# A change to a kernel

A Trainium2 kernel in raw Bass for eight cores. Each change is traced through the code before it is run; then its result is given, and at the end why.

## The inputs

From the reference program:

~~~python
kernel_name = 'mk_prb_d1_jaxref_2048_6486e7'
def setup_inputs(seed: int = 0):
    np.random.seed(seed)
    _w = jnp.asarray
    def _L0_attn_setup():
        import jax, jax.numpy as jnp
        import numpy as np
        D_MODEL = 2048
        NUM_HEADS = 16
        NUM_GROUPS = 4
        HEAD_DIM = D_MODEL // NUM_HEADS
        ROPE_THETA = 10000.0
        def apply_rope(x):
            B, S, H, Dh = x.shape
            inv_freq = 1.0 / ROPE_THETA ** (jnp.arange(0, Dh, 2, dtype=jnp.float32) / Dh)
            pos = jnp.arange(S, dtype=jnp.float32)
            ang = pos[:, None] * inv_freq[None, :]
            cos = jnp.cos(ang)[None, :, None, :]
            sin = jnp.sin(ang)[None, :, None, :]
            x1 = x[..., 0::2]
            x2 = x[..., 1::2]
            r1 = x1 * cos - x2 * sin
            r2 = x1 * sin + x2 * cos
            return jnp.stack([r1, r2], axis=-1).reshape(B, S, H, Dh)
        key = jax.random.key(seed)
        kx, kq, kk, kv, ko = jax.random.split(key, 5)
        B, S = (4, 4096)
        x = jax.random.normal(kx, (B, S, D_MODEL), dtype=jnp.float32)
        init = 0.02
        Wq = jax.random.normal(kq, (D_MODEL, D_MODEL), dtype=jnp.float32) * init
        Wk = jax.random.normal(kk, (D_MODEL, D_MODEL), dtype=jnp.float32) * init
        Wv = jax.random.normal(kv, (D_MODEL, D_MODEL), dtype=jnp.float32) * init
        Wo = jax.random.normal(ko, (D_MODEL, D_MODEL), dtype=jnp.float32) * init
        return {'x': x, 'Wq': Wq, 'Wk': Wk, 'Wv': Wv, 'Wo': Wo}
    _L0_attn_in = _L0_attn_setup()
    def _L0_ffn_setup():
        import jax, jax.numpy as jnp
        import numpy as np
        DIM = 2048
        HID = 5632
        ZERO_POINT = 128.0
        def _qlinear(x, wq, scale):
            W = (wq.astype(jnp.float32) - ZERO_POINT) * scale[:, None]
            return jnp.einsum('bsd,hd->bsh', x, W)
        key = jax.random.key(seed)
        ks = jax.random.split(key, 7)
        B, S = (4, 2048)
        sg = jax.random.uniform(ks[1], (HID,)) * (0.02 / np.sqrt(DIM)) + 0.0001
        su = jax.random.uniform(ks[3], (HID,)) * (0.02 / np.sqrt(DIM)) + 0.0001
        sd = jax.random.uniform(ks[5], (DIM,)) * (0.02 / np.sqrt(HID)) + 0.0001
        return {'x': jax.random.normal(ks[0], (B, S, DIM), dtype=jnp.float32), 'wq_gate': jax.random.randint(ks[2], (HID, DIM), 0, 256, dtype=jnp.int32), 's_gate': sg, 'wq_up': jax.random.randint(ks[4], (HID, DIM), 0, 256, dtype=jnp.int32), 's_up': su, 'wq_down': jax.random.randint(ks[6], (DIM, HID), 0, 256, dtype=jnp.int32), 's_down': sd}
    _L0_ffn_in = _L0_ffn_setup()
    _d = {
        "L0_attn_x": _L0_attn_in["x"],
        "L0_attn_Wq": _L0_attn_in["Wq"],
        "L0_attn_Wk": _L0_attn_in["Wk"],
        "L0_attn_Wv": _L0_attn_in["Wv"],
        "L0_attn_Wo": _L0_attn_in["Wo"],
        "L0_ffn_wq_gate": _L0_ffn_in["wq_gate"],
        "L0_ffn_s_gate": _L0_ffn_in["s_gate"],
        "L0_ffn_wq_up": _L0_ffn_in["wq_up"],
        "L0_ffn_s_up": _L0_ffn_in["s_up"],
        "L0_ffn_wq_down": _L0_ffn_in["wq_down"],
        "L0_ffn_s_down": _L0_ffn_in["s_down"],
    }
    _x0 = _d["L0_attn_x"]
    _d["L0_attn_x"] = jax.random.normal(jax.random.fold_in(jax.random.key(seed), 1), (2, 8192, 2048), dtype=_x0.dtype)
    del _x0
    return _d
~~~

## The kernel

This version passes the check below. Parts that the changes do not touch are left out, as marked.

~~~python
import numpy as np
import contextlib
import ml_dtypes
import concourse.bass as bass
import concourse.mybir as mybir
from concourse.bass_utils import run_bass_kernel_spmd
F32 = mybir.dt.float32
BF16 = mybir.dt.bfloat16
U8 = mybir.dt.uint8
AF = mybir.ActivationFunctionType
ALU = mybir.AluOpType
AX = mybir.AxisListType
D = 2048
HID = 5632
NH = 16
T = 2048
CH = 1024
NCH = 2
NGRP = CH // 8
NBAT = NGRP // 4
PERM = [(h % 4) * 4 + h // 4 for h in range(NH)]
RSQ = 0.08838834764831845
EPS = 1e-5
SHIFT = -8.0
KB = 1024
GP = (7, 7, 8)
GOFF = (0, 7, 14)
EARLY = 4
X1A, X2B, DAB, S1, SA, SB, S2 = range(7)
D1, D7, D2, D5, D6 = range(5)
class Unit:
    def __init__(self, kind, c, u, i, nj):
        self.kind = kind
        self.c = c
        self.u = u
        self.i = i
        self.nj = nj
        self.ct = -1
        self.mat = self.pr = self.g = self.j = self.op = 0
        self.ld = 0
# ... lines 41 to 44 left out
    ct = 0
    def unit(kind, c, nj):
        un = Unit(kind, c, len(units), n[kind], nj)
        n[kind] += 1
        units.append(un)
        queue = (kind in ("qkv", "wo"), un.u % 2)
        loaded[queue] = loaded.get(queue, 0) + 1
        un.ld = loaded[queue]
        return un
# ... lines 54 to 73 left out
def build_program():
    nc = bass.Bass("TRN2", target_bir_lowering=False)
    dx = nc.dram_tensor("x", [T, D], F32, kind="ExternalInput").ap()
    dwq = nc.dram_tensor("wq", [8, 128, 4096], BF16, kind="ExternalInput").ap()
    dwk = nc.dram_tensor("wk", [8, 128, 4096], BF16, kind="ExternalInput").ap()
    dwv = nc.dram_tensor("wv", [8, 128, 4096], BF16, kind="ExternalInput").ap()
    dwo = nc.dram_tensor("wo", [8, 128, 4096], BF16, kind="ExternalInput").ap()
    dwg = nc.dram_tensor("wg", [22, 128, 4096], U8, kind="ExternalInput").ap()
    dwu = nc.dram_tensor("wu", [22, 128, 4096], U8, kind="ExternalInput").ap()
    dwd = nc.dram_tensor("wd", [8, 128, 11264], U8, kind="ExternalInput").ap()
    dsg = nc.dram_tensor("sg", [44, 128], F32, kind="ExternalInput").ap()
    dsu = nc.dram_tensor("su", [44, 128], F32, kind="ExternalInput").ap()
    dsd = nc.dram_tensor("sd", [16, 128], F32, kind="ExternalInput").ap()
    deye = nc.dram_tensor("eye", [128, 128], F32, kind="ExternalInput").ap()
    dmskt = nc.dram_tensor("mskt", [128, 512], BF16, kind="ExternalInput").ap()
    dy = nc.dram_tensor("y", [T, D], F32, kind="ExternalOutput").ap()
    scr = nc.dram_tensor("scr", [NCH, 8, 128, 2048], F32).ap()
    xnd = nc.dram_tensor("xnd", [CH, D], BF16).ap()
    BASE = 17408
    names = {}
    def at(name, shape, dt, o):
        k = names[name] = names.get(name, 0) + 1
        return nc.alloc_sbuf_tensor_at(f"{name}_{k}", shape, dt, offset=BASE + int(o))
    X7 = at("X7", [128, 7 * 4096], BF16, 0)
    R1, R2, R3 = 56 * KB, 88 * KB, 120 * KB
    Kb = at("Kb", [128, 16384], BF16, R1)
    AT = [at("att", [128, 512], BF16, R1 + 28 * KB + 1024 * k) for k in range(4)]
    YT = [at("yt", [128, 1024], BF16, R1 + 28 * KB + 2048 * k) for k in range(2)]
    xbuf = [at("xbuf", [128, 2048], F32, R1 + 8 * KB * k) for k in range(4)]
    Qb = at("Qb", [128, 16384], BF16, R2)
    xn_b = [at("xn_b", [128, 2048], BF16, R2 + 4 * KB * k) for k in range(4)]
    TX = [at("TX", [128, 8192], BF16, o) for o in (R2 + 16 * KB, R3 + 16 * KB)]
    ACTP = [at("actp", [128, 3584], BF16, (R1 if j < 4 else R2) + 7 * KB * (j % 4)) for j in range(8)]
    Vb = at("Vb", [128, 16384], BF16, R3)
    xb1 = [at("xb1", [128, 2048], F32, R3 + 8 * KB * k) for k in range(2)]
    xn1 = [at("xn1", [128, 2048], BF16, R3 + 16 * KB + 4 * KB * k) for k in range(2)]
    asum = at("asum", [128, 12288], BF16, R3)
    ASUM = {SB: 0, SA: 4096, DAB: 8192}
    ST = [at("st", [128, 2048], F32, R3 + 8 * KB * k) for k in range(2)]
    STW = [at("stw", [128, 2048], F32, o) for o in (R3 + 24 * KB, 194 * KB)]
    RAW = [at("raw", [128, 4096], BF16, (152 + 8 * k) * KB) for k in range(2)]
    DF = [at("wdf", [128, 5120], BF16, (168 + 10 * k) * KB) for k in range(2)]
    SNAP = [at("snap", [128, 512], F32, (188 + 2 * k) * KB) for k in range(3)]
    EB = [at("e_b", [128, 512], BF16, 194 * KB + 1024 * k) for k in range(4)]
    G = at("gate", [128, 2048], BF16, 194 * KB)
    TMP = at("acttmp", [128, 1024], BF16, 198 * KB)
    VT = [at("vt", [128, 576], BF16, 200 * KB + 1152 * k) for k in range(3)]
    OT = [at("outT", [128, 2048], BF16, (194 + 4 * k) * KB) for k in range(2)]
    m = 200 * KB + 3 * 1152
    def ata(name, shape, dt, nbytes):
        nonlocal m
        m = (m + 63) // 64 * 64
        t = at(name, shape, dt, m)
        m += nbytes
        return t
# ... lines 129 to 133 left out
    suT = ata("suT", [128, 44], F32, 192)
# ... lines 135 to 145 left out
    p0 = nc.alloc_psum_tensor("p0", [128, 512], F32)
    p1 = nc.alloc_psum_tensor("p1", [128, 512], F32)
    p2 = nc.alloc_psum_tensor("p2", [128, 512], F32)
    p3 = nc.alloc_psum_tensor("p3", [128, 512], F32)
    ps = nc.alloc_psum_tensor("ps", [128, 2048], F32)
    BA, BB, BC, BF = p0[:], p1[:], p2[:], p3[:]
    def sideb(k):
        return ps[:].bitcast(BF16)[:, k * 1024:(k + 1) * 1024]
    stx = contextlib.ExitStack()
    def sem(name):
        return stx.enter_context(nc.semaphore(name))
# ... lines 157 to 162 left out
    s_xt = sem("s_xt")
    s_raw = [sem(f"s_raw{k}") for k in range(2)]
    s_r8 = [sem(f"s_r8{k}") for k in range(2)]
    s_do = [sem(f"s_do{k}") for k in range(2)]
    s_acc = [sem(f"s_acc{k}") for k in range(2)]
    s_scr = [sem(f"s_scr{k}") for k in range(2)]
    s_vt = [sem(f"s_vt{k}") for k in range(3)]
    s_at = [sem(f"s_at{k}") for k in range(4)]
# ... lines 171 to 185 left out
    p_prod = sem("p_prod")
    v_df = sem("v_df")
    a_ct = sem("a_ct")
    a_sn = sem("a_sn")
    v_c = sem("v_c")
    a_qe = sem("a_qe")
    a_we = sem("a_we")
    a_g = sem("a_g")
    v_a = sem("v_a")
    v_as = sem("v_as")
# ... lines 196 to 206 left out
    v_at = sem("v_at")
    DST = [Qb, Kb, Vb]
    DW = [dwq, dwk, dwv]
    UNITS = schedule()
    PER = len(UNITS) // NCH
    QKV = 24
    EF0 = QKV
    WO0 = QKV + 2 * EARLY
    FZ0 = PER - 8
    TILES = (0, 4, 1, 5, 2, 6, 3, 7)
    SC_AT = (2, 4, 6, 7)
    AV_AT = {4: (1, 3, 5, 6), 5: (1, 3, 5, 6, 7)}
    AV_N = (4, 5, 4, 5, 4, 5, 5)
    AV_0 = (0, 4, 9, 13, 18, 22, 27)
    def batch(n):
        return n // 2 + 16 * (n % 2)
    def scores_of(un, m):
        if un.kind == "qkv" and un.mat == 2 and m in SC_AT:
            return 4 * un.pr + SC_AT.index(m)
        return None
    def av_of(un, m):
        k = un.u - un.c * PER - EF0
        if 0 <= k < len(AV_N) and m in AV_AT[AV_N[k]]:
            return AV_0[k] + AV_AT[AV_N[k]].index(m)
        return None
    def view(t, off, dims):
        row = t[:].ap[0][0]
        return bass.AP(t, off, [[row, 128]] + dims)
    def operand(un, name, j):
        if un.kind in ("qkv", "gate", "up"):
            return X7[:, (name * 8 + j) * 512:(name * 8 + j + 1) * 512]
        if un.kind == "wo":
            if name in ASUM:
                return asum[:, ASUM[name] + j * 512:ASUM[name] + (j + 1) * 512]
            return quarter(name)[:, j]
        return act(name, j)
    def quarter(name):
        o = {X1A: 0, S2: 64, S1: 8192, X2B: 8192 + 64}[name]
        return view(Qb, o, [[8, 8], [128, 64], [1, 8]])
    def act(name, j):
        return ACTP[j][:, name * 512:(name + 1) * 512]
    def block(un, k, j):
        o = (k * un.nj + j) * 128
        return RAW[un.u % 2][:, o:o + 128]
    def diff(un, k, j):
        o = (k * un.nj + j) * 128
        return DF[un.u % 2][:, o:o + 128]
    def qkv_dst(un, b, tb):
        ob = 2 * un.pr + b
        slot = PERM[ob] if un.mat == 0 else ob
        return DST[un.mat][:].rearrange("p (g s i) -> p g s i", s=NH, i=8)[:, tb * 64:(tb + 1) * 64, slot, :]
    def by8(ap):
        return ap.rearrange("p (g i) -> p g i", i=8)
    def issue_x(e, k, half):
        if k >= 4:
            e.wait_ge(a_xn, 2 * (k - 3))
        rows = TILES[k] * 128 + 64 * half
        e.dma_start(xbuf[k % 4][64 * half:64 * half + 64, :], dx[rows:rows + 64, :]).then_inc(s_x[k % 4], 16)
    def sync_program(e):
        def load_raw(un):
            u = un.u
            if u >= 2:
                e.wait_ge(v_df, 2 * (u - 2) + 2)
                e.wait_ge(p_prod, 7 * (u - 2) + 2)
            src = DW[un.mat][un.pr] if un.kind == "qkv" else dwo[un.op]
            e.dma_start(RAW[u % 2][:], src).then_inc(s_raw[u % 2], 16)
        def turn_v(c, n):
            t = NBAT * c + n
            if n >= 3:
                e.wait_ge(p_av, t - 2)
            else:
                e.wait_ge(v_one, c + 1)
            b = batch(n)
            e.dma_start_transpose(view(VT[n % 3], 0, [[144, 4], [1, 128]]),
                                  Vb[:, b * 512:(b + 1) * 512]).then_inc(s_vt[n % 3], 16)
        def turn_a(c, n):
            e.wait_ge(a_at, NBAT * c + n + 1)
            b = batch(n)
            e.dma_start_transpose(view(Qb, b * 512, [[128, 4], [1, 128]]), AT[n % 4][:]).then_inc(s_at[n % 4], 16)
        def store_partial(un):
            k = un.op % 2
            e.wait_ge(a_we, 2 * un.i + 2)
            e.wait_ge(v_c, 5 * un.u + 5)
            e.dma_start(scr[un.c, un.op], STW[k][:]).then_inc(s_do[k], 16)
        def load_last(un):
            k = un.op % 2
            e.wait_ge(s_acc[0], 16 * 8 * (un.c + 1))
            e.wait_ge(s_acc[1], 16 * 8 * (un.c + 1))
            if un.op >= 2:
                e.wait_ge(v_f, 4 * (un.i - 1))
            e.dma_start(ST[k][:], scr[un.c, un.op]).then_inc(s_scr[k], 16)
        def turn_rows():
            e.wait_ge(p_prod, 7 * FZ0)
            e.wait_ge(s_xn[0], 16 * 4)
            e.wait_ge(s_xn[1], 16 * 4)
            e.wait_ge(s_do[0], 16 * 4)
            for t, o, r, q in ((X7, X1A * 4096, 0, 0), (TX[1], 0, 512, 0), (X7, X2B * 4096, 512, 1024),
                               (TX[1], 4096, 0, 1024)):
                e.dma_start_transpose(view(t, o, [[512, 8], [1, 512]]), xnd[r:r + 512, q:q + 1024]).then_inc(s_xt, 16)
        for c in range(NCH):
# ... lines 307 to 319 left out
            for n in range(3):
                turn_v(c, n)
            for n in range(NBAT):
                if n == 28:
                    load_raw(UNITS[base + WO0])
                turn_a(c, n)
                if n + 3 < NBAT:
                    turn_v(c, n + 3)
            load_raw(UNITS[base + WO0 + 1])
            for k in range(8):
                if k + 2 < 8:
                    load_raw(UNITS[base + WO0 + k + 2])
# ... lines 332 to 342 left out
    def gpsimd_program(e):
# ... lines 344 to 348 left out
        def load_row(i):
            if i >= 2:
                e.wait_ge(a_xn, 2 * (8 + i - 1))
            rows = CH + 128 * i
            e.dma_start(xb1[i % 2][:], dx[rows:rows + 128, :]).then_inc(s_x1[i % 2], 16)
        def store_row(i):
            e.wait_ge(a_xn, 2 * (8 + i + 1))
            e.dma_start(xnd[128 * i:128 * i + 128, :], xn1[i % 2][:]).then_inc(s_xn[i % 2], 16)
        def copy_rows(k):
            e.dma_start(dy[128 * k:128 * k + 128, :], dx[128 * k:128 * k + 128, :]).then_inc(s_yx, 16)
        def load_raw(un):
            u = un.u
            e.wait_ge(v_df, 2 * (u - 2) + 2)
            e.wait_ge(p_prod, 7 * (u - 2) + 2)
            if un.kind == "gate":
                src = dwg[GOFF[un.g] + un.j]
            elif un.kind == "up":
                src = dwu[GOFF[un.g] + un.j]
            else:
                src = dwd[un.op][:, GOFF[un.g] * 512:(GOFF[un.g] + un.nj) * 512]
            e.dma_start(RAW[u % 2][:, 0:un.nj * 512], src).then_inc(s_r8[u % 2], 16)
        def add_partial(un):
            k = un.op % 2
            e.wait_ge(a_f, 4 * un.i + 4)
            if un.op == 0 and un.g == 0:
                e.wait_ge(s_do[0], 16 * 4 * (un.c + 1))
                e.wait_ge(s_do[1], 16 * 4 * (un.c + 1))
            if un.op == 0 and un.g == 1:
                e.wait_ge(s_acc[0], 16 * (8 * un.c + 4))
                e.wait_ge(s_acc[1], 16 * (8 * un.c + 4))
            e.dma_start(scr[un.c, un.op], ST[k][:], accum_op=ALU.add).then_inc(s_acc[k], 16)
        def add_out(un):
            if un.c == 0 and un.op == 0:
                e.wait_ge(s_yx, 16 * 16)
            for h in range(2):
                e.wait_ge(a_yt, 2 * un.i + h + 1)
                rows = dy[un.c * CH + h * 512:un.c * CH + (h + 1) * 512, :].rearrange("(j p) cc -> p j cc", p=128)
                e.dma_start(rows[:, :, un.op * 256:(un.op + 1) * 256],
                            YT[h][:].rearrange("p (j cc) -> p j cc", j=4), accum_op=ALU.add).then_inc(s_y[h], 16)
        for c in range(NCH):
            base = c * PER
            if c == 0:
                e.wait_ge(a_xn, 2 * 8)
                load_row(0)
                load_row(1)
                for i in range(8):
                    store_row(i)
                    copy_rows(2 * i)
                    copy_rows(2 * i + 1)
                    if i + 2 < 8:
                        load_row(i + 2)
            for k in range(EF0, PER):
# ... lines 401 to 403 left out
                    load_raw(UNITS[base + k + 1])
                if k + 2 < PER and UNITS[base + k + 2].ct >= 0:
                    load_raw(UNITS[base + k + 2])
                if un.kind == "fa":
                    add_partial(un)
                if un.kind == "fz" and un.op > 0:
                    add_out(UNITS[base + k - 1])
            add_out(UNITS[base + PER - 1])
    def tensor_program(e):
        def wait_b(w):
            if w.kind == "qkv":
                e.wait_ge(a_qe, 2 * w.i + 1)
            elif w.kind == "wo":
                e.wait_ge(a_we, 2 * w.i + 1)
            elif w.kind == "gate":
                e.wait_ge(a_g, 4 * w.i + 1)
            elif w.kind == "up":
                e.wait_ge(v_a, 4 * w.i + 1)
            elif w.kind == "fa":
                e.wait_ge(a_f, 4 * w.i + 1)
            else:
                e.wait_ge(v_f, 4 * w.i + 1)
        def wait_c(w):
            if w.kind == "qkv":
                e.wait_ge(a_qe, 2 * w.i + 2)
            elif w.kind == "wo":
                e.wait_ge(a_we, 2 * w.i + 2)
            elif w.kind == "gate":
                e.wait_ge(a_g, 4 * w.i + 2)
            elif w.kind == "up":
                e.wait_ge(v_a, 4 * w.i + 2)
            elif w.kind == "fa":
                e.wait_ge(a_f, 4 * w.i + 2)
            else:
                e.wait_ge(v_f, 4 * w.i + 2)
        def product(un, bank, weights, k, name, first):
            for j in range(un.nj):
                ins = e.matmul(bank, weights(un, k, j), operand(un, name, j),
                               start=(first and j == 0), stop=(j == un.nj - 1), skip_group_check=True)
            ins.then_inc(p_prod, 1)
        def scores(c, n):
            t = NBAT * c + n
            b = batch(n)
            if n == 0:
                last = UNITS[c * PER + 15]
                e.wait_ge(a_qe, 2 * last.i + 2)
                e.wait_ge(v_c, 5 * last.u + 5)
            if n >= 4:
                e.wait_ge(a_exp, t - 3)
            bank = ps[:, (n % 4) * 512:(n % 4 + 1) * 512]
            for j in range(4):
                g = b * 4 + j
                ins = e.matmul(bank[:, j * 128:(j + 1) * 128], Kb[:, g * 128:(g + 1) * 128],
                               Qb[:, g * 128:(g + 1) * 128], start=True, stop=True, skip_group_check=True)
            ins.then_inc(p_sc, 1)
# ... lines 459 to 473 left out
        def beside(un, m):
            n = scores_of(un, m)
            if n is not None:
                scores(un.c, n)
            n = av_of(un, m)
            if n is not None:
                with_v(un.c, n)
        def unit(un):
# ... lines 482 to 488 left out
                else:
                    e.wait_ge(s_xt, 16 * 4)
                e.wait_ge(v_xs, 12 * (un.c + 1))
            if un.kind == "wo" and un.op == 0:
                e.wait_ge(v_at, 10 * (un.c + 1))
            if un.kind in ("fa", "fz") and un.op == 0:
                e.wait_ge(v_as, 3 * (22 * un.c + GOFF[un.g] + GP[un.g]))
            if w is not None:
                wait_b(w)
            if un.ct >= 0:
                e.wait_ge(a_ct, un.ct + 1)
            else:
                e.wait_ge(s_raw[u % 2], 16 * un.ld)
            product(un, BB, block, 0, SB, True)
            beside(un, 1)
            if w is not None:
                wait_c(w)
            product(un, BC, block, 3, SA, True)
            beside(un, 2)
            if w is not None:
                e.wait_ge(v_c, 5 * w.u + 4)
            e.wait_ge(v_df, 2 * u + 1)
            product(un, BA, diff, D1, DAB, True)
            beside(un, 3)
            e.wait_ge(a_sn, 3 * u + 1)
            e.wait_ge(v_df, 2 * u + 2)
            product(un, BB, diff, D5, X2B, False)
            beside(un, 4)
            if un.kind == "fz" and un.op > 0:
                transposes(UNITS[u - 1])
            e.wait_ge(a_sn, 3 * u + 2)
            product(un, BC, diff, D2, X1A, False)
            beside(un, 5)
            e.wait_ge(a_sn, 3 * u + 3)
            product(un, BA, diff, D7, S2, False)
            beside(un, 6)
            product(un, BF, diff, D6, S1, False)
            beside(un, 7)
        def transposes(un):
            ot = OT[un.op % 2]
            e.wait_ge(v_f, 4 * un.i + 4)
            for h, tiles in ((0, (2, 1)), (1, (0, 3))):
                if un.op >= 2:
                    e.wait_ge(a_yt, 2 * (un.i - 2) + h + 1)
                bank = sideb(2 * (un.op % 2) + h)
                for j in range(4):
                    for b in range(2):
                        o = tiles[b] * 512 + j * 128
                        ins = e.transpose(bank[:, j * 256 + b * 128:j * 256 + (b + 1) * 128], ot[:, o:o + 128], eye_b[:])
                ins.then_inc(p_tp, 1)
# ... lines 539 to 562 left out
        for un in UNITS:
# ... lines 564 to 566 left out
    def vector_program(e):
# ... lines 568 to 580 left out
        def mask(c, n):
            t = NBAT * c + n
            b = batch(n)
            if t == 0:
                e.wait_ge(s_msk, 16)
            e.wait_ge(a_exp, t + 1)
            e.tensor_tensor(Qb[:, b * 512:(b + 1) * 512], EB[n % 4][:], mkt[:], ALU.min).then_inc(v_pm, 1)
        def inverse(c, n):
            t = NBAT * c + n
            e.wait_ge(p_av, t + 1)
            if n >= 3:
                e.wait_ge(a_at, t - 2)
            e.reciprocal(ri4[:, (n % 3) * 4:(n % 3) * 4 + 4],
                         view(ps, (n % 2) * 1024 + 128, [[256, 4]])).then_inc(v_ri, 1)
        def attn_sums(c, q):
            def part(name):
                o = {X1A: 0, S2: 64, S1: 8192, X2B: 8192 + 64}[name] + 32 * q * 128
                return view(Qb, o, [[8, 8], [128, 32], [1, 8]])
            def dst(name):
                return view(asum, ASUM[name] + 256 * q, [[512, 8], [8, 32], [1, 8]])
            for k in range(4):
                e.wait_ge(s_at[k], 16 * (8 * c + 4 * (q + 1)))
            if q == 0:
                for k in range(3):
                    e.wait_ge(s_vt[k], 16 * (c + 1) * len(range(k, NBAT, 3)))
            else:
                e.wait_ge(p_av, NBAT * (c + 1))
            e.tensor_tensor(dst(SB), part(S1), part(X2B), ALU.add).then_inc(v_at, 1)
            e.tensor_tensor(dst(SA), part(X1A), part(S2), ALU.add).then_inc(v_at, 1)
            e.tensor_tensor(dst(DAB), part(X1A), part(X2B), ALU.subtract).then_inc(v_at, 1)
            n = 10 * c + 5 * q
            e.wait_ge(v_at, n + 2)
            e.tensor_tensor(part(S2), part(S2), part(X2B), ALU.add).then_inc(v_at, 1)
            e.tensor_tensor(part(S1), part(S1), part(X1A), ALU.add).then_inc(v_at, 1)
        def stats(n, buf):
            sl = n % 4
            for j in range(4):
                ins = e.bn_stats(bn6[:, 24 * sl + 6 * j:24 * sl + 6 * j + 6], buf[:, 512 * j:512 * (j + 1)])
            ins.then_inc(v_bn, 1)
            e.wait_ge(v_bn, n + 1)
            e.bn_aggr(mv2[:, 2 * sl:2 * sl + 2], bn6[:, 24 * sl:24 * sl + 24]).then_inc(v_agg, 1)
        def scale_of(n):
            sl = n % 4
            e.wait_ge(a_std, n + 1)
            e.reciprocal(rstd[:, sl:sl + 1], stdt[:, sl:sl + 1]).then_inc(v_rc, 1)
            e.wait_ge(v_rc, n + 1)
            e.tensor_scalar(nmr[:, sl:sl + 1], mv2[:, 2 * sl:2 * sl + 1], rstd[:, sl:sl + 1], -1.0,
                            ALU.mult, ALU.mult).then_inc(v_nmr, 1)
        def sums(c, q):
            col = q * 128
            tx = view(TX[c], col, [[4096, 2], [512, 8], [1, 128]])
            e.tensor_tensor(view(X7, S1 * 4096 + col, [[4096, 2], [512, 8], [1, 128]]), tx,
                            view(X7, X1A * 4096 + col, [[0, 2], [512, 8], [1, 128]]), ALU.add).then_inc(v_xs, 1)
            e.tensor_tensor(view(X7, SB * 4096 + col, [[4096, 2], [512, 8], [1, 128]]), tx,
                            view(X7, X2B * 4096 + col, [[0, 2], [512, 8], [1, 128]]), ALU.add).then_inc(v_xs, 1)
            e.tensor_tensor(view(X7, DAB * 4096 + col, [[512, 8], [1, 128]]),
                            view(X7, X1A * 4096 + col, [[512, 8], [1, 128]]),
                            view(X7, X2B * 4096 + col, [[512, 8], [1, 128]]), ALU.subtract).then_inc(v_xs, 1)
# ... lines 639 to 649 left out
        def beside(un, m):
            n = scores_of(un, m)
            if n is not None:
                mask(un.c, n)
            n = av_of(un, m)
            if n is not None:
                inverse(un.c, n)
        def unit(un):
# ... lines 658 to 709 left out
            if un.kind == "fz":
                e.scalar_tensor_tensor(ot[:, 512:1024], BC, sdT[:, o1:o1 + 1], st[:, 512:1024],
                                       ALU.mult, ALU.add).then_inc(v_f, 1)
            if un.kind == "wo":
                if un.op >= 2:
                    e.wait_ge(s_do[un.op % 2], 16 * (i // 2))
            beside(un, 5)
            e.wait_ge(p_prod, 7 * u + 6)
            e.wait_ge(v_c, 5 * u + 2)
            if un.kind == "qkv":
                e.tensor_tensor(qkv_dst(un, 0, 0), by8(s3[:]), by8(BA), ALU.add).then_inc(v_c, 1)
            elif un.kind == "wo":
                e.tensor_tensor(STW[un.op % 2][:, 1024:1536], s3[:], BA, ALU.add).then_inc(v_c, 1)
            else:
                e.tensor_tensor(s3[:], s3[:], BA, ALU.add).then_inc(v_c, 1)
            if un.kind == "up":
                e.wait_ge(v_c, 5 * u + 4)
                e.scalar_tensor_tensor(act(X1A, un.j), s3[:], suT[:, h0:h0 + 1], G[:, 1024:1536],
                                       ALU.mult, ALU.mult).then_inc(v_a, 1)
            if un.kind == "fz":
                e.wait_ge(v_c, 5 * u + 4)
                e.scalar_tensor_tensor(ot[:, 1024:1536], s3[:], sdT[:, o0:o0 + 1], st[:, 1024:1536],
                                       ALU.mult, ALU.add).then_inc(v_f, 1)
            beside(un, 6)
            e.wait_ge(p_prod, 7 * u + 7)
            e.wait_ge(v_c, 5 * u + 3)
            if un.kind == "qkv":
                e.tensor_tensor(qkv_dst(un, 1, 1), by8(s1[:]), by8(BF), ALU.add).then_inc(v_c, 1)
            elif un.kind == "wo":
                e.tensor_tensor(STW[un.op % 2][:, 1536:2048], s1[:], BF, ALU.add).then_inc(v_c, 1)
            else:
                e.tensor_tensor(s1[:], s1[:], BF, ALU.add).then_inc(v_c, 1)
            if un.kind == "up":
                e.wait_ge(v_c, 5 * u + 5)
                e.scalar_tensor_tensor(act(X2B, un.j), s1[:], suT[:, h1:h1 + 1], G[:, 1536:2048],
                                       ALU.mult, ALU.mult).then_inc(v_a, 1)
                e.wait_ge(v_a, 4 * i + 4)
                a = ACTP[un.j]
                tmp = view(TMP, 0, [[512, 2], [1, 512]])
                e.tensor_tensor(view(a, S1 * 512, [[512, 2], [1, 512]]), tmp,
                                view(a, X1A * 512, [[0, 2], [1, 512]]), ALU.add).then_inc(v_as, 1)
                e.tensor_tensor(view(a, SB * 512, [[512, 2], [1, 512]]), tmp,
                                view(a, X2B * 512, [[0, 2], [1, 512]]), ALU.add).then_inc(v_as, 1)
                e.tensor_tensor(act(DAB, un.j), act(X1A, un.j), act(X2B, un.j), ALU.subtract).then_inc(v_as, 1)
            if un.kind == "fz":
                e.wait_ge(v_c, 5 * u + 5)
                e.scalar_tensor_tensor(ot[:, 1536:2048], s1[:], sdT[:, o1:o1 + 1], st[:, 1536:2048],
                                       ALU.mult, ALU.add).then_inc(v_f, 1)
            beside(un, 7)
            if k == EF0 + 6:
                attn_sums(un.c, 0)
            if k == EF0 + 7:
                attn_sums(un.c, 1)
            if un.kind == "fz" and un.c == 0 and 3 <= un.op <= 6:
                if un.op == 3:
# ... lines 765 to 771 left out
        def evict_xnt(i):
            pb = sideb((2 * i + 1) % 4)
            e.wait_ge(p_tr, 2 * i + 2)
            col = TILES[i] % 4 * 128
            if TILES[i] < 4:
                dst = view(TX[0], 4096 + col, [[512, 8], [1, 128]])
            else:
                dst = view(X7, X2B * 4096 + col, [[512, 8], [1, 128]])
            e.tensor_copy(dst, pb.rearrange("p (k t) -> p k t", t=128)).then_inc(v_xnt, 1)
# ... lines 781 to 796 left out
        for un in UNITS:
# ... lines 798 to 804 left out
    def scalar_program(e):
        def center(un):
            u, n = un.u, un.nj * 128
            e.wait_ge(v_df, 2 * u + 2)
            blocks = view(RAW[u % 2], 0, [[3 * n, 2], [1, n]])
            e.activation(blocks, blocks, AF.Identity, bias=zp_t[:]).then_inc(a_ct, 1)
# ... lines 811 to 821 left out
        def exponential(c, n):
            t = NBAT * c + n
            e.wait_ge(p_sc, t + 1)
            if n >= 4:
                e.wait_ge(v_pm, t - 3)
            e.activation(EB[n % 4][:], ps[:, (n % 4) * 512:(n % 4 + 1) * 512], AF.Exp, bias=shift_t[:],
                         scale=RSQ).then_inc(a_exp, 1)
# ... lines 829 to 838 left out
        def beside(un, m):
            n = scores_of(un, m)
            if n is not None:
                exponential(un.c, n)
            n = av_of(un, m)
            if n is not None:
                scaled(un.c, n)
        def out_tiles(un):
            for h in range(2):
                e.wait_ge(p_tp, 2 * un.i + h + 1)
                if un.i > 0:
                    e.wait_ge(s_y[h], 16 * un.i)
                e.activation(YT[h][:], sideb(2 * (un.op % 2) + h), AF.Copy).then_inc(a_yt, 1)
        def unit(un):
# ... lines 853 to 860 left out
            beside(un, 1)
            e.wait_ge(p_prod, 7 * u + 2)
            if w is not None:
                e.wait_ge(v_c, 5 * w.u + 3)
            e.activation(s4[:], BC, AF.Copy).then_inc(a_sn, 1)
            beside(un, 2)
            if u + 1 < len(UNITS) and UNITS[u + 1].ct >= 0:
                center(UNITS[u + 1])
            e.wait_ge(p_prod, 7 * u + 3)
            if w is not None:
                e.wait_ge(v_c, 5 * w.u + 5)
            e.activation(BF, BA, AF.Copy).then_inc(a_sn, 1)
            beside(un, 3)
            if un.c == 0 and k < 16:
                normalize(un)
            if un.kind == "fz" and un.op > 0:
                out_tiles(UNITS[u - 1])
# ... lines 878 to 890 left out
                beside(un, 6)
                beside(un, 7)
            if un.kind == "wo":
                st = STW[un.op % 2]
                if un.op >= 2:
                    e.wait_ge(s_do[un.op % 2], 16 * (i // 2))
                elif un.op == 0:
                    e.wait_ge(v_at, 10 * (un.c + 1))
                e.wait_ge(v_c, 5 * u + 2)
                e.activation(st[:, 0:512], BB, AF.Copy).then_inc(a_we, 1)
                e.wait_ge(v_c, 5 * u + 3)
                e.activation(st[:, 512:1024], BC, AF.Copy).then_inc(a_we, 1)
            if un.kind == "gate":
                h0, h1 = 2 * (GOFF[un.g] + un.j), 2 * (GOFF[un.g] + un.j) + 1
                if i > 0:
                    e.wait_ge(v_a, 4 * i)
                if un.g == 0 and un.j == EARLY:
                    e.wait_ge(s_do[1], 16 * 4 * (un.c + 1))
                e.wait_ge(v_c, 5 * u + 2)
                e.activation(G[:, 0:512], BB, AF.Silu, scale=sgT[:, h0:h0 + 1]).then_inc(a_g, 1)
                beside(un, 4)
                e.wait_ge(v_c, 5 * u + 3)
# ... lines 913 to 940 left out
        def root(n):
            sl = n % 4
            e.wait_ge(v_agg, n + 1)
            e.activation(stdt[:, sl:sl + 1], mv2[:, 2 * sl + 1:2 * sl + 2], AF.Sqrt, bias=eps_t[:]).then_inc(a_std, 1)
        def normalize(un):
            k = un.u
            t, sl = k // 2, (8 + k // 2) % 4
            if k % 2 == 0:
                root(8 + t)
            else:
                e.wait_ge(v_nmr, 8 + t + 1)
                if t >= 2:
                    e.wait_ge(s_xn[t % 2], 16 * (t // 2))
                for h in range(2):
                    e.activation(xn1[t % 2][:, h * 1024:(h + 1) * 1024], xb1[t % 2][:, h * 1024:(h + 1) * 1024],
                                 AF.Identity, bias=nmr[:, sl:sl + 1], scale=rstd[:, sl:sl + 1]).then_inc(a_xn, 1)
        for i in range(4):
            issue_x(e, i, 1)
        for k, (dst, w, bank) in enumerate(((sgT, 44, BA), (suT, 44, BB), (sdT, 16, BC))):
# ... lines 960 to 962 left out
        def evict_xnt(i):
            e.wait_ge(p_tr, 2 * i + 1)
            col = TILES[i] % 4 * 128
            if TILES[i] < 4:
                dst = view(X7, X1A * 4096 + col, [[512, 8], [1, 128]])
            else:
                dst = view(TX[0], col, [[512, 8], [1, 128]])
            e.activation(dst, sideb((2 * i) % 4).rearrange("p (k t) -> p k t", t=128), AF.Copy).then_inc(a_xnt, 1)
# ... lines 971 to 984 left out
        for un in UNITS:
# ... lines 986 to 996 left out
_NC_CACHE = {}
def _prep_weights(Wq, Wk, Wv, Wo, wq_gate, wq_up, wq_down):
    def proj_tile(W):
        t = np.ascontiguousarray(W.T).reshape(16, 128, 8, 2, 128).transpose(2, 1, 3, 0, 4).reshape(8, 128, 4096)
        t = np.ascontiguousarray(t)
        return np.ascontiguousarray(
            t.view(np.uint8).reshape(8, 128, 4096, 4)[..., 2:4]).view(ml_dtypes.bfloat16).reshape(8, 128, 4096)
    def low_byte(a):
        a = np.ascontiguousarray(a)
        return np.ascontiguousarray(a.view(np.uint8).reshape(*a.shape, 4)[..., 0])
    def gu_tile(W):
        return low_byte(np.ascontiguousarray(W.T).reshape(16, 128, 22, 2, 128).transpose(2, 1, 3, 0, 4).reshape(22, 128, 4096))
# ... lines 1009 to 1012 left out
def kernel(L0_attn_x, L0_attn_Wq, L0_attn_Wk, L0_attn_Wv, L0_attn_Wo,
# ... lines 1014 to 1016 left out
    wq, wk, wv, wo, wg, wu, wd = _prep_weights(
        np.asarray(L0_attn_Wq, np.float32), np.asarray(L0_attn_Wk, np.float32),
        np.asarray(L0_attn_Wv, np.float32), np.asarray(L0_attn_Wo, np.float32),
        np.asarray(L0_ffn_wq_gate, np.int32), np.asarray(L0_ffn_wq_up, np.int32),
        np.asarray(L0_ffn_wq_down, np.int32))
# ... lines 1022 to 1026 left out
    mskt = np.tile(np.where(idx[:, None] % 8 == idx[None, :] % 8, 3e38, 0.0), (1, 4)).astype(ml_dtypes.bfloat16)
# ... lines 1028 to 1039 left out
~~~

## The check

Each version is built for the chip and then run in the instruction-level simulator with its race detector on. The run must end, and the outputs must be finite and agree with the reference within bounds. A version can fail by a data race, a semaphore race, a deadlock, NaN or inf, wrong values, a read of memory that it has not written, or a refusal by the build. The simulator fills memory that was never written with NaN and refuses most reads of bytes that still belong to an earlier tile.

## Change 1, to the kernel above

~~~diff
--- before.py
+++ after.py
@@ -25,7 +25,7 @@
 KB = 1024
 GP = (7, 7, 8)
 GOFF = (0, 7, 14)
-EARLY = 4
+EARLY = 5
 X1A, X2B, DAB, S1, SA, SB, S2 = range(7)
 D1, D7, D2, D5, D6 = range(5)
 class Unit:
@@ -104,13 +104,14 @@
     xn_b = [at("xn_b", [128, 2048], BF16, R2 + 4 * KB * k) for k in range(4)]
     TX = [at("TX", [128, 8192], BF16, o) for o in (R2 + 16 * KB, R3 + 16 * KB)]
     ACTP = [at("actp", [128, 3584], BF16, (R1 if j < 4 else R2) + 7 * KB * (j % 4)) for j in range(8)]
+    ACT4 = at("actp", [128, 3584], BF16, 144 * KB)
     Vb = at("Vb", [128, 16384], BF16, R3)
     xb1 = [at("xb1", [128, 2048], F32, R3 + 8 * KB * k) for k in range(2)]
     xn1 = [at("xn1", [128, 2048], BF16, R3 + 16 * KB + 4 * KB * k) for k in range(2)]
     asum = at("asum", [128, 12288], BF16, R3)
-    ASUM = {SB: 0, SA: 4096, DAB: 8192}
+    ASUM = {SB: 0, SA: 2048, DAB: 4096}
     ST = [at("st", [128, 2048], F32, R3 + 8 * KB * k) for k in range(2)]
-    STW = [at("stw", [128, 2048], F32, o) for o in (R3 + 24 * KB, 194 * KB)]
+    STW = [at("stw", [128, 512], F32, o) for o in (R1 + 28 * KB, 194 * KB, 196 * KB, R1 + 30 * KB, 198 * KB, 200 * KB)]
     RAW = [at("raw", [128, 4096], BF16, (152 + 8 * k) * KB) for k in range(2)]
     DF = [at("wdf", [128, 5120], BF16, (168 + 10 * k) * KB) for k in range(2)]
     SNAP = [at("snap", [128, 512], F32, (188 + 2 * k) * KB) for k in range(3)]
@@ -163,7 +164,7 @@
     s_xt = sem("s_xt")
     s_raw = [sem(f"s_raw{k}") for k in range(2)]
     s_r8 = [sem(f"s_r8{k}") for k in range(2)]
-    s_do = [sem(f"s_do{k}") for k in range(2)]
+    s_do = [sem(f"s_do{k}") for k in range(6)]
     s_acc = [sem(f"s_acc{k}") for k in range(2)]
     s_scr = [sem(f"s_scr{k}") for k in range(2)]
     s_vt = [sem(f"s_vt{k}") for k in range(3)]
@@ -215,9 +216,12 @@
     FZ0 = PER - 8
     TILES = (0, 4, 1, 5, 2, 6, 3, 7)
     SC_AT = (2, 4, 6, 7)
-    AV_AT = {4: (1, 3, 5, 6), 5: (1, 3, 5, 6, 7)}
-    AV_N = (4, 5, 4, 5, 4, 5, 5)
-    AV_0 = (0, 4, 9, 13, 18, 22, 27)
+    AV_AT = {1: (6,), 3: (1, 3, 5), 4: (1, 3, 5, 6)}
+    AV_N = (1, 4, 4, 4, 4, 4, 4, 4, 3)
+    AV_0 = (0, 1, 5, 9, 13, 17, 21, 25, 29)
+    def staged(un, q):
+        n = 32 * un.c + 4 * un.op + q
+        return n % 6, n // 6
     def batch(n):
         return n // 2 + 16 * (n % 2)
     def scores_of(un, m):
@@ -237,14 +241,16 @@
             return X7[:, (name * 8 + j) * 512:(name * 8 + j + 1) * 512]
         if un.kind == "wo":
             if name in ASUM:
-                return asum[:, ASUM[name] + j * 512:ASUM[name] + (j + 1) * 512]
+                return view(asum, ASUM[name] + j * 256, [[6144, 2], [1, 256]])
             return quarter(name)[:, j]
-        return act(name, j)
+        return act(un, name, j)
     def quarter(name):
         o = {X1A: 0, S2: 64, S1: 8192, X2B: 8192 + 64}[name]
         return view(Qb, o, [[8, 8], [128, 64], [1, 8]])
-    def act(name, j):
-        return ACTP[j][:, name * 512:(name + 1) * 512]
+    def pair(un, j):
+        return ACT4 if un.g == 0 and j == 4 else ACTP[j]
+    def act(un, name, j):
+        return pair(un, j)[:, name * 512:(name + 1) * 512]
     def block(un, k, j):
         o = (k * un.nj + j) * 128
         return RAW[un.u % 2][:, o:o + 128]
@@ -284,10 +290,13 @@
             b = batch(n)
             e.dma_start_transpose(view(Qb, b * 512, [[128, 4], [1, 128]]), AT[n % 4][:]).then_inc(s_at[n % 4], 16)
         def store_partial(un):
-            k = un.op % 2
-            e.wait_ge(a_we, 2 * un.i + 2)
-            e.wait_ge(v_c, 5 * un.u + 5)
-            e.dma_start(scr[un.c, un.op], STW[k][:]).then_inc(s_do[k], 16)
+            for q in range(4):
+                if q < 2:
+                    e.wait_ge(a_we, 2 * un.i + q + 1)
+                else:
+                    e.wait_ge(v_c, 5 * un.u + q + 2)
+                k, n = staged(un, q)
+                e.dma_start(scr[un.c, un.op][:, q * 512:(q + 1) * 512], STW[k][:]).then_inc(s_do[k], 16)
         def load_last(un):
             k = un.op % 2
             e.wait_ge(s_acc[0], 16 * 8 * (un.c + 1))
@@ -299,7 +308,6 @@
             e.wait_ge(p_prod, 7 * FZ0)
             e.wait_ge(s_xn[0], 16 * 4)
             e.wait_ge(s_xn[1], 16 * 4)
-            e.wait_ge(s_do[0], 16 * 4)
             for t, o, r, q in ((X7, X1A * 4096, 0, 0), (TX[1], 0, 512, 0), (X7, X2B * 4096, 512, 1024),
                                (TX[1], 4096, 0, 1024)):
                 e.dma_start_transpose(view(t, o, [[512, 8], [1, 512]]), xnd[r:r + 512, q:q + 1024]).then_inc(s_xt, 16)
@@ -320,11 +328,11 @@
             for n in range(3):
                 turn_v(c, n)
             for n in range(NBAT):
-                if n == 28:
+                if n == 30:
                     load_raw(UNITS[base + WO0])
-                turn_a(c, n)
                 if n + 3 < NBAT:
                     turn_v(c, n + 3)
+                turn_a(c, n)
             load_raw(UNITS[base + WO0 + 1])
             for k in range(8):
                 if k + 2 < 8:
@@ -371,8 +379,8 @@
             k = un.op % 2
             e.wait_ge(a_f, 4 * un.i + 4)
             if un.op == 0 and un.g == 0:
-                e.wait_ge(s_do[0], 16 * 4 * (un.c + 1))
-                e.wait_ge(s_do[1], 16 * 4 * (un.c + 1))
+                for p in range(6):
+                    e.wait_ge(s_do[p], 16 * len(range(p, 32 * (un.c + 1), 6)))
             if un.op == 0 and un.g == 1:
                 e.wait_ge(s_acc[0], 16 * (8 * un.c + 4))
                 e.wait_ge(s_acc[1], 16 * (8 * un.c + 4))
@@ -385,6 +393,7 @@
                 rows = dy[un.c * CH + h * 512:un.c * CH + (h + 1) * 512, :].rearrange("(j p) cc -> p j cc", p=128)
                 e.dma_start(rows[:, :, un.op * 256:(un.op + 1) * 256],
                             YT[h][:].rearrange("p (j cc) -> p j cc", j=4), accum_op=ALU.add).then_inc(s_y[h], 16)
+        copied = 0
         for c in range(NCH):
             base = c * PER
             if c == 0:
@@ -393,8 +402,6 @@
                 load_row(1)
                 for i in range(8):
                     store_row(i)
-                    copy_rows(2 * i)
-                    copy_rows(2 * i + 1)
                     if i + 2 < 8:
                         load_row(i + 2)
             for k in range(EF0, PER):
@@ -404,6 +411,9 @@
                     load_raw(UNITS[base + k + 1])
                 if k + 2 < PER and UNITS[base + k + 2].ct >= 0:
                     load_raw(UNITS[base + k + 2])
+                if un.c == 0 and un.kind in ("gate", "up") and un.i >= EARLY and copied < 16:
+                    copy_rows(copied)
+                    copied += 1
                 if un.kind == "fa":
                     add_partial(un)
                 if un.kind == "fz" and un.op > 0:
@@ -441,6 +451,25 @@
                 ins = e.matmul(bank, weights(un, k, j), operand(un, name, j),
                                start=(first and j == 0), stop=(j == un.nj - 1), skip_group_check=True)
             ins.then_inc(p_prod, 1)
+        def last_pair_last(un, w):
+            three = ((BB, block, 0, SB), (BC, block, 3, SA), (BA, diff, D1, DAB))
+            for bank, weights, k, name in three:
+                if name == SB:
+                    wait_b(w)
+                    e.wait_ge(a_ct, un.ct + 1)
+                elif name == SA:
+                    wait_c(w)
+                else:
+                    e.wait_ge(v_c, 5 * w.u + 4)
+                    e.wait_ge(v_df, 2 * un.u + 1)
+                for j in range(un.nj - 1):
+                    e.matmul(bank, weights(un, k, j), operand(un, name, j), start=(j == 0), stop=False,
+                             skip_group_check=True)
+            e.wait_ge(v_as, 3 * (22 * un.c + GOFF[un.g] + GP[un.g]))
+            for bank, weights, k, name in three:
+                j = un.nj - 1
+                e.matmul(bank, weights(un, k, j), operand(un, name, j), start=False, stop=True,
+                         skip_group_check=True).then_inc(p_prod, 1)
         def scores(c, n):
             t = NBAT * c + n
             b = batch(n)
@@ -489,36 +518,43 @@
                 else:
                     e.wait_ge(s_xt, 16 * 4)
                 e.wait_ge(v_xs, 12 * (un.c + 1))
-            if un.kind == "wo" and un.op == 0:
-                e.wait_ge(v_at, 10 * (un.c + 1))
+            first = un.kind == "wo" and un.op == 0
+            if first:
+                e.wait_ge(v_at, 10 * un.c + 6)
             if un.kind in ("fa", "fz") and un.op == 0:
-                e.wait_ge(v_as, 3 * (22 * un.c + GOFF[un.g] + GP[un.g]))
-            if w is not None:
-                wait_b(w)
-            if un.ct >= 0:
-                e.wait_ge(a_ct, un.ct + 1)
-            else:
-                e.wait_ge(s_raw[u % 2], 16 * un.ld)
-            product(un, BB, block, 0, SB, True)
-            beside(un, 1)
-            if w is not None:
-                wait_c(w)
-            product(un, BC, block, 3, SA, True)
-            beside(un, 2)
-            if w is not None:
-                e.wait_ge(v_c, 5 * w.u + 4)
-            e.wait_ge(v_df, 2 * u + 1)
-            product(un, BA, diff, D1, DAB, True)
-            beside(un, 3)
+                e.wait_ge(v_as, 3 * (22 * un.c + GOFF[un.g] + GP[un.g] - 1))
+                last_pair_last(un, w)
+            else:
+                if w is not None:
+                    wait_b(w)
+                if un.ct >= 0:
+                    e.wait_ge(a_ct, un.ct + 1)
+                else:
+                    e.wait_ge(s_raw[u % 2], 16 * un.ld)
+                product(un, BB, block, 0, SB, True)
+                beside(un, 1)
+                if w is not None:
+                    wait_c(w)
+                if first:
+                    e.wait_ge(v_at, 10 * un.c + 7)
+                product(un, BC, block, 3, SA, True)
+                beside(un, 2)
+                if first:
+                    e.wait_ge(v_at, 10 * un.c + 10)
+                if w is not None:
+                    e.wait_ge(v_c, 5 * w.u + 4)
+                e.wait_ge(v_df, 2 * u + 1)
+                product(un, BA, diff, D1, DAB, True)
+                beside(un, 3)
             e.wait_ge(a_sn, 3 * u + 1)
             e.wait_ge(v_df, 2 * u + 2)
             product(un, BB, diff, D5, X2B, False)
             beside(un, 4)
-            if un.kind == "fz" and un.op > 0:
-                transposes(UNITS[u - 1])
             e.wait_ge(a_sn, 3 * u + 2)
             product(un, BC, diff, D2, X1A, False)
             beside(un, 5)
+            if un.kind == "fz" and un.op > 0:
+                transposes(UNITS[u - 1])
             e.wait_ge(a_sn, 3 * u + 3)
             product(un, BA, diff, D7, S2, False)
             beside(un, 6)
@@ -597,12 +633,12 @@
                 o = {X1A: 0, S2: 64, S1: 8192, X2B: 8192 + 64}[name] + 32 * q * 128
                 return view(Qb, o, [[8, 8], [128, 32], [1, 8]])
             def dst(name):
-                return view(asum, ASUM[name] + 256 * q, [[512, 8], [8, 32], [1, 8]])
+                return view(asum, 6144 * q + ASUM[name], [[256, 8], [8, 32], [1, 8]])
             for k in range(4):
                 e.wait_ge(s_at[k], 16 * (8 * c + 4 * (q + 1)))
             if q == 0:
                 for k in range(3):
-                    e.wait_ge(s_vt[k], 16 * (c + 1) * len(range(k, NBAT, 3)))
+                    e.wait_ge(s_vt[k], 16 * (c * len(range(k, NBAT, 3)) + 8))
             else:
                 e.wait_ge(p_av, NBAT * (c + 1))
             e.tensor_tensor(dst(SB), part(S1), part(X2B), ALU.add).then_inc(v_at, 1)
@@ -710,21 +746,21 @@
             if un.kind == "fz":
                 e.scalar_tensor_tensor(ot[:, 512:1024], BC, sdT[:, o1:o1 + 1], st[:, 512:1024],
                                        ALU.mult, ALU.add).then_inc(v_f, 1)
-            if un.kind == "wo":
-                if un.op >= 2:
-                    e.wait_ge(s_do[un.op % 2], 16 * (i // 2))
             beside(un, 5)
             e.wait_ge(p_prod, 7 * u + 6)
             e.wait_ge(v_c, 5 * u + 2)
             if un.kind == "qkv":
                 e.tensor_tensor(qkv_dst(un, 0, 0), by8(s3[:]), by8(BA), ALU.add).then_inc(v_c, 1)
             elif un.kind == "wo":
-                e.tensor_tensor(STW[un.op % 2][:, 1024:1536], s3[:], BA, ALU.add).then_inc(v_c, 1)
+                p, n = staged(un, 2)
+                if n > 0:
+                    e.wait_ge(s_do[p], 16 * n)
+                e.tensor_tensor(STW[p][:], s3[:], BA, ALU.add).then_inc(v_c, 1)
             else:
                 e.tensor_tensor(s3[:], s3[:], BA, ALU.add).then_inc(v_c, 1)
             if un.kind == "up":
                 e.wait_ge(v_c, 5 * u + 4)
-                e.scalar_tensor_tensor(act(X1A, un.j), s3[:], suT[:, h0:h0 + 1], G[:, 1024:1536],
+                e.scalar_tensor_tensor(act(un, X1A, un.j), s3[:], suT[:, h0:h0 + 1], G[:, 1024:1536],
                                        ALU.mult, ALU.mult).then_inc(v_a, 1)
             if un.kind == "fz":
                 e.wait_ge(v_c, 5 * u + 4)
@@ -736,29 +772,32 @@
             if un.kind == "qkv":
                 e.tensor_tensor(qkv_dst(un, 1, 1), by8(s1[:]), by8(BF), ALU.add).then_inc(v_c, 1)
             elif un.kind == "wo":
-                e.tensor_tensor(STW[un.op % 2][:, 1536:2048], s1[:], BF, ALU.add).then_inc(v_c, 1)
+                p, n = staged(un, 3)
+                if n > 0:
+                    e.wait_ge(s_do[p], 16 * n)
+                e.tensor_tensor(STW[p][:], s1[:], BF, ALU.add).then_inc(v_c, 1)
             else:
                 e.tensor_tensor(s1[:], s1[:], BF, ALU.add).then_inc(v_c, 1)
             if un.kind == "up":
                 e.wait_ge(v_c, 5 * u + 5)
-                e.scalar_tensor_tensor(act(X2B, un.j), s1[:], suT[:, h1:h1 + 1], G[:, 1536:2048],
+                e.scalar_tensor_tensor(act(un, X2B, un.j), s1[:], suT[:, h1:h1 + 1], G[:, 1536:2048],
                                        ALU.mult, ALU.mult).then_inc(v_a, 1)
                 e.wait_ge(v_a, 4 * i + 4)
-                a = ACTP[un.j]
+                a = pair(un, un.j)
                 tmp = view(TMP, 0, [[512, 2], [1, 512]])
                 e.tensor_tensor(view(a, S1 * 512, [[512, 2], [1, 512]]), tmp,
                                 view(a, X1A * 512, [[0, 2], [1, 512]]), ALU.add).then_inc(v_as, 1)
                 e.tensor_tensor(view(a, SB * 512, [[512, 2], [1, 512]]), tmp,
                                 view(a, X2B * 512, [[0, 2], [1, 512]]), ALU.add).then_inc(v_as, 1)
-                e.tensor_tensor(act(DAB, un.j), act(X1A, un.j), act(X2B, un.j), ALU.subtract).then_inc(v_as, 1)
+                e.tensor_tensor(act(un, DAB, un.j), act(un, X1A, un.j), act(un, X2B, un.j), ALU.subtract).then_inc(v_as, 1)
             if un.kind == "fz":
                 e.wait_ge(v_c, 5 * u + 5)
                 e.scalar_tensor_tensor(ot[:, 1536:2048], s1[:], sdT[:, o1:o1 + 1], st[:, 1536:2048],
                                        ALU.mult, ALU.add).then_inc(v_f, 1)
             beside(un, 7)
-            if k == EF0 + 6:
+            if k == EF0 + 5:
                 attn_sums(un.c, 0)
-            if k == EF0 + 7:
+            if k == EF0 + 8:
                 attn_sums(un.c, 1)
             if un.kind == "fz" and un.c == 0 and 3 <= un.op <= 6:
                 if un.op == 3:
@@ -864,13 +903,13 @@
                 e.wait_ge(v_c, 5 * w.u + 3)
             e.activation(s4[:], BC, AF.Copy).then_inc(a_sn, 1)
             beside(un, 2)
-            if u + 1 < len(UNITS) and UNITS[u + 1].ct >= 0:
-                center(UNITS[u + 1])
             e.wait_ge(p_prod, 7 * u + 3)
             if w is not None:
                 e.wait_ge(v_c, 5 * w.u + 5)
             e.activation(BF, BA, AF.Copy).then_inc(a_sn, 1)
             beside(un, 3)
+            if u + 1 < len(UNITS) and UNITS[u + 1].ct >= 0:
+                center(UNITS[u + 1])
             if un.c == 0 and k < 16:
                 normalize(un)
             if un.kind == "fz" and un.op > 0:
@@ -891,21 +930,26 @@
                 beside(un, 6)
                 beside(un, 7)
             if un.kind == "wo":
-                st = STW[un.op % 2]
-                if un.op >= 2:
-                    e.wait_ge(s_do[un.op % 2], 16 * (i // 2))
-                elif un.op == 0:
-                    e.wait_ge(v_at, 10 * (un.c + 1))
+                if un.op == 0:
+                    for p in range(4):
+                        e.wait_ge(s_at[p], 16 * 8 * (un.c + 1))
+                p, n = staged(un, 0)
+                if n > 0:
+                    e.wait_ge(s_do[p], 16 * n)
                 e.wait_ge(v_c, 5 * u + 2)
-                e.activation(st[:, 0:512], BB, AF.Copy).then_inc(a_we, 1)
+                e.activation(STW[p][:], BB, AF.Copy).then_inc(a_we, 1)
+                p, n = staged(un, 1)
+                if n > 0:
+                    e.wait_ge(s_do[p], 16 * n)
                 e.wait_ge(v_c, 5 * u + 3)
-                e.activation(st[:, 512:1024], BC, AF.Copy).then_inc(a_we, 1)
+                e.activation(STW[p][:], BC, AF.Copy).then_inc(a_we, 1)
             if un.kind == "gate":
                 h0, h1 = 2 * (GOFF[un.g] + un.j), 2 * (GOFF[un.g] + un.j) + 1
                 if i > 0:
                     e.wait_ge(v_a, 4 * i)
                 if un.g == 0 and un.j == EARLY:
-                    e.wait_ge(s_do[1], 16 * 4 * (un.c + 1))
+                    for p in (1, 2, 4, 5):
+                        e.wait_ge(s_do[p], 16 * len(range(p, 32 * (un.c + 1), 6)))
                 e.wait_ge(v_c, 5 * u + 2)
                 e.activation(G[:, 0:512], BB, AF.Silu, scale=sgT[:, h0:h0 + 1]).then_inc(a_g, 1)
                 beside(un, 4)
~~~

### Trace

1. The diff in order.
- `EARLY` 4→5, so `WO0` = 24+10 = 34.
- `ACT4`: 7 KB at 144 KB. `ASUM` offsets 0/2048/4096. `STW`: six 2 KB slots at 84, 194, 196, 86, 198, 200 KB. `s_do` ×6.
- AV tables over nine units; `staged`; `wo` sum operand with dims `[[6144, 2],[1, 256]]`; `pair`/`act(un, ...)`.
- `store_partial` by quarters; `turn_rows` loses its `s_do[0]` wait; `n == 30`; `turn_v` ahead of `turn_a`.
- `add_partial` waits on six semaphores; `copy_rows` moves.
- `last_pair_last`; split `v_at` waits; `transposes` one product later.
- `attn_sums` layout, `s_vt` count and places (units 5 and 8).
- `center` after the `BF` copy; scalar staging waits; gate wait on slots 1, 2, 4, 5.

2. AV tables. Counts 1+4·7+3 = 32, and starts 0,1,5,…,25,29 agree. Units k=0..8 hold n=0..31; k=9 (up 4) holds none. The `m` values used lie in {1,3,5,6}. The old table used these on gates and ups, so the engines' `beside` calls exist for both.

3. Do `asum` and V collide? `attn_sums(c,0)` runs at the end of unit 5 and writes elements 0..6143, bytes 120–132 KB, which is `Vb` columns 0..6143, batches b=0..11. By `batch(n)` these are even n=0..22; odd n begin at column 8192. The wait `16 * (c * len(...) + 8)` covers eight turns per slot, n=0..23. That is sufficient, and n=24 (b=12, column 6144) sits exactly beyond. The second half, 132–144 KB, waits `p_av` ≥ 32(c+1), after every V turn has been consumed.

4. Can that wait be met? `turn_v(23)` waits for `p_av` = 21, so AV 20, at unit 5, m=6 (AV_0[5]=17, so 17..20). On sync it follows `turn_a(19)`, which needs scaled 19 at m=5 of unit 5. The vector engine has already issued inverse 19 and 20 there. With the old order `turn_a(20)` would merely have come first; the new order only frees it earlier. No cycle. Slot 0's ninth turn (n=24) is issued only after AV 21, which reads the eighth turn's tile, so the partial count cannot be met by a later DMA. How `with_v` waits is left out.

5. Source rows for q=0: columns 0..4095 and 8192..12287 of `Qb`, batches 0–7 and 16–23, n=0..15. `s_at[k]` ≥ 16(8c+4) is n=0..15. Covered.

6. Sum layout. `dst` is 6144q + ASUM + j·256 + g·8 + i; the operand reads j·256 in each half, 2×256 = 512 columns. `quarter` runs g=0..63, i=0..7, so column order agrees. Each name takes 2048, three take 6144, two halves 12288: the tensor's size.

7. `v_at`: the second call gives 10c+6 (SB), +7 (SA), +8 (DAB), +9 (S2), +10 (S1). PE waits 6, 7 and 10 before the matching products; S2 and S1 come after 10. Exact.

8. `ACT4`, 144–151 KB, lies over `Vb` and `TX[1]` (136–152), not over `asum` (to 144) or `ST` (to 136). It is written by the vector engine in unit 9, after that engine waited `p_av` at the end of unit 8. Reader: fa of g=0 after `v_as`. `turn_rows` overwrites it after `p_prod` ≥ 7·FZ0, after those reads. The dropped `s_do[0]` wait guarded the old slot at 144 KB; no new slot lies in 136–152 KB.

9. Could sync lock at `n == 30`? `load_raw(WO0)` waits `v_df` and two products of unit k=8. `turn_a(29)` before it needs AV 29 at unit 8, m=1. `turn_v(31)` was issued at n=28 and needs AV 28, unit 7. Unit 8 needs `turn_a(30)` and `turn_a(31)` only in `attn_sums(c,1)` at its end, and the load needs nothing of that. The queue moves on.

10. Staging, c=0: op0 uses slots 0,1 (scalar), 2,3 (vector); op1 uses 4,5,0,1. Slot 0 and slot 3 lie on `AT`: scalar now waits all `s_at` at op 0, and the vector engine did in `attn_sums`. Slots 1 and 2 lie on `G`: up 4's reads finish before the vector's own `v_a` wait, and scalar waits `v_c` 5u+2 of a later unit. Slot 4 lies on `TMP`, read in up 4; the scalar write waits for a `v_c` of wo 1. Slot 5 lies on `VT`, used up after AV 31. c=1 begins at n=32: slot 2, use 5; slot 2's earlier uses are 2,8,14,20,26, so 80 is exact. Then slots 3,4,5,0,1, with the same owners ordered by the same waits.

11. Stores: q=2 waits 5u+4, q=3 waits 5u+5, which are the s3 and s1 additions. A slot is refilled only after its last store completed, so no two DMAs share one `s_do` in flight. For progress, op's q=2 needs the store of op−1's q=0, which stands behind a load gated by two products of op−1. No cycle shows; the loop's tail is partly left out.

12. Later users: gate 5 waits slots 1, 2, 4, 5 fully, which covers `G`, `TMP` and `OT`. `YT` on 84–88 is reached through the `s_do` waits in `add_partial`, then `s_acc`, `s_scr`, `v_f`, `p_tp`.

13. `last_pair_last`: three accumulations in three banks, each with one `start` at j=0. The Trainium skill's PSUM page says a first matmul clears flags only for its own bank, so interleaving is sound. Bank-release waits are kept, and `p_prod` rises 1,2,3 after each last matmul. RAW is released at the second, when all block reads are over. Pairs before the last are covered by 3·(…−1). The vector's work on the last pair does not wait on this unit's products.

14. `transposes` now needs `a_sn` 3u+2; scalar gives all three before `out_tiles`. `center` later only delays `a_ct`; its `v_df` source waits on nothing printed after it. `diffs` is left out.

15. `copy_rows`: gates and ups with i≥5 number 34, so all 16 are issued before fz; `add_out` waits 256.

16. The old two-argument `act` and whole-row `STW` appear in no printed line. The riskiest new access is the early `asum` write over live V, closed by `16 * (c * len(range(k, NBAT, 3)) + 8)`. No fault was found; the version is expected to pass, with the left-out `diffs` and `unit` lines the remaining doubt.

Verdict before the run: it passes the check (chance of passing: 87 in 100).

### Result

The version passed the check. It also gave the right result on a Trainium2 chip.

## Why change 1 passed

A near version deadlocked:

~~~text
DeadlockException: Deadlock detected!
simulate(): machine quiescent with 5 timeline(s) still parked — deadlock:
  Core 0: DVE waits for SP, SP waits for ACT, ACT waits for DVE.
  Core 0: DVE is stuck at I-16277 (EventSemaphore, just before kernel.py:644): s_vt0 (Sem126) is 144 and must be >= 176. SP I-307 (DmaTransposeAnt, kernel.py:286) would add 16, but comes 11 instructions after I-296, where SP is stuck; 12 more instructions would add to it.
[cut]
~~~

From that version to this one:

~~~diff
--- before.py
+++ after.py
@@ -110,5 +110,5 @@
     xn1 = [at("xn1", [128, 2048], BF16, R3 + 16 * KB + 4 * KB * k) for k in range(2)]
     asum = at("asum", [128, 12288], BF16, R3)
-    ASUM = {SB: 0, SA: 4096, DAB: 8192}
+    ASUM = {SB: 0, SA: 2048, DAB: 4096}
     ST = [at("st", [128, 2048], F32, R3 + 8 * KB * k) for k in range(2)]
     STW = [at("stw", [128, 512], F32, o) for o in (R1 + 28 * KB, 194 * KB, 196 * KB, R1 + 30 * KB, 198 * KB, 200 * KB)]
@@ -242,5 +242,5 @@
         if un.kind == "wo":
             if name in ASUM:
-                return asum[:, ASUM[name] + j * 512:ASUM[name] + (j + 1) * 512]
+                return view(asum, ASUM[name] + j * 256, [[6144, 2], [1, 256]])
             return quarter(name)[:, j]
         return act(un, name, j)
@@ -634,10 +634,10 @@
                 return view(Qb, o, [[8, 8], [128, 32], [1, 8]])
             def dst(name):
-                return view(asum, ASUM[name] + 256 * q, [[512, 8], [8, 32], [1, 8]])
+                return view(asum, 6144 * q + ASUM[name], [[256, 8], [8, 32], [1, 8]])
             for k in range(4):
                 e.wait_ge(s_at[k], 16 * (8 * c + 4 * (q + 1)))
             if q == 0:
                 for k in range(3):
-                    e.wait_ge(s_vt[k], 16 * (c + 1) * len(range(k, NBAT, 3)))
+                    e.wait_ge(s_vt[k], 16 * (c * len(range(k, NBAT, 3)) + 8))
             else:
                 e.wait_ge(p_av, NBAT * (c + 1))
~~~

The easiest place to break is `attn_sums(un.c, 0)`, moved to the end of unit `EF0 + 5`. The vector engine stops there until V turns have landed, while later turns need work that this engine issues afterwards.

In the passing version the wait is `16 * (c * len(range(k, NBAT, 3)) + 8)`: 128 per slot at c = 0, turns n = 0 to 23. The last needs AV 20, which belongs to unit 5. The layout `6144 * q + ASUM[name]` makes the smaller wait safe, since q = 0 overwrites only V batches 0 to 11 (even n up to 22).

The near version spread q = 0 in runs of 256 columns across the whole of `asum`, over V batches 0 to 23 (n up to 30), so it waited for all 11 turns of slot 0: 176. The message shows 144, nine turns, so turn 24 had landed. SP then stood at the `a_at` wait of `turn_a` for n = 21: at a wait and a transpose per turn, the transpose of turn 27 comes 11 instructions after it, as the message says. That wait needs ACT, which by the message waits for the vector engine; inverse 21 lies in unit 6, behind the blocked wait. Turn 27 never came. The rule comes from the code and the message: a wait must not count work that depends on the waiting engine's later instructions.

The trace in hindsight. The forecast was right. Steps 3 and 4 decided it: batches 0 to 11 against eight turns per slot, and turn 23 needing only AV 20, inside unit 5. Both recount correctly.

Step 10, "with the same owners ordered by the same waits", is false if it means the writing engine: at c = 0 slot 2 is vector's q = 2 of op 0, at c = 1 scalar's q = 0, held by `v_c` at 5u + 2. Slots 4 and 5 pass to vector at op 0.

Steps 4, 11 and 14 rested partly on left-out lines (`with_v`, the sync loop's tail, `diffs`); the pass settles those doubts for this run.

To carry over. When a change moves a blocking wait earlier in an engine's stream, count which increments it demands and check that none depends on that engine's own later instructions; if the wait is cut down, check that the bytes overwritten shrink to match.
